# A change to a kernel

A Trainium2 kernel in raw Bass. Each change is traced through the code before it is run; then its result is given, and at the end why.

## The inputs

From the reference program:

~~~python
kernel_name = 'mk_macaron_d1_jaxref_r8_7745a9'
~~~

The reference program's inputs, by name, type and shape:

~~~text
L0_attn_x: float32 [8, 1024, 128]
L0_attn_Wq: float32 [128, 128]
L0_attn_bq: float32 [128]
L0_attn_Wk: float32 [128, 128]
L0_attn_bk: float32 [128]
L0_attn_Wv: float32 [128, 128]
L0_attn_bv: float32 [128]
L0_attn_Wo: float32 [128, 128]
L0_attn_bo: float32 [128]
L0_ffn_wqkv: float32 [2, 128, 1536]
L0_ffn_q_scale: float32 [2, 64]
L0_ffn_k_scale: float32 [2, 64]
L0_ffn_wo: float32 [2, 512, 128]
L0_ffn_ln_g: float32 [2, 128]
L0_ffn_ln_b: float32 [2, 128]
L0_ffn_w1: float32 [2, 128, 682]
L0_ffn_b1: float32 [2, 682]
L0_ffn_w2: float32 [2, 341, 128]
L0_ffn_b2: float32 [2, 128]
~~~

## The kernel

This version passes the check below. Parts that the changes do not touch are left out, as marked.

~~~python
from contextlib import ExitStack
import numpy as np
import concourse.bass as bass
from concourse import mybir
F32 = mybir.dt.float32
BF16 = mybir.dt.bfloat16
ACT = mybir.ActivationFunctionType
ALU = mybir.AluOpType
AX_X = mybir.AxisListType.X
P = 128
HEADS, DH, WIN = 8, 64, 64
INNER = HEADS * DH
HALF = P // 2
DEPTH = 2
HID = int(P * 4 * 2 / 3)
HID_CHUNKS = [(c, min(P, HID - c)) for c in range(0, HID, P)]
GROUP = 4
GCOLS = GROUP * P
QK_SCALE = 8.0
MASKED = -1e30
HD1 = DH + 1
BANK = 512
KT = WIN + P
def rotary_tables(n):
    half = np.arange(0, DH, 2, dtype=np.float32)
# ... lines 26 to 31 left out
    cos, sin = np.cos(freqs), np.sin(freqs)
# ... lines 33 to 46 left out
def macaron(nc, x_in, wq_in, bq_in, wk_in, bk_in, wv_in, bv_in, wo_in, bo_in,
            wqkv_in, qs_in, ks_in, fwo_in, lng_in, lnb_in, w1_in, b1_in, w2_in, b2_in,
            rot_in, mask_in, id_in, out):
    B, N, D = x_in.shape
    MT = N // P
# ... lines 52 to 55 left out
    with ExitStack() as whole:
        def keep(name, shape, dt=F32):
            return whole.enter_context(nc.sbuf_tensor(name, shape, dt))
        X = keep("X", [P, NT, D])
        Y = keep("Y", [P, NT, D])
        ident = keep("ident", [P, P])
        neg_half = keep("neg_half", [P, 16])
        ones_row = keep("ones_row", [1, P])
        psum = whole.enter_context(nc.psum_tensor("psum", [P, 8 * BANK], F32))
# ... lines 65 to 69 left out
        def bank(i, lo=0, hi=BANK, rows=slice(0, P)):
            return psum[rows, i * BANK + lo:i * BANK + hi]
# ... lines 72 to 82 left out
def wait(engine, semaphore, value):
    if value is not None and not (isinstance(value, int) and value <= 0):
        engine.wait_ge(semaphore, value)
def load_and_constants(nc, sems, X, ident, neg_half, ones_row, x_rows, id_in, B, MT):
    with ExitStack() as ctx:
# ... lines 88 to 91 left out
        def _(sp):
            for b in range(B):
                sp.dma_start(X[:, b * MT:(b + 1) * MT, :], x_rows[b]).then_inc(loaded, 16)
            sp.dma_start(ident[:], id_in).then_inc(loaded, 16)
            sp.wait_ge(loaded, 16 * (B + 1))
        @block.vector
        def _(dve):
            nc.vector.memset(neg_half[:], -0.5).then_inc(consts, 1)
            nc.vector.memset(ones_row[:], 1.0).then_inc(consts, 1)
            dve.wait_ge(consts, 2)
def layer_norm(nc, sems, name, src, dst, neg_half, B, MT):
    with ExitStack() as ctx:
# ... lines 104 to 118 left out
        def _(dve):
# ... lines 120 to 129 left out
            def normalise(b):
                dve.wait_ge(rstd_done, b + 1)
                for m in range(MT):
                    nc.vector.tensor_scalar(dst[:, b * MT + m, :], src[:, b * MT + m, :],
                                            mean_var[:, b % 2, m, 0:1], rstd[:, b % 2, m:m + 1],
                                            ALU.subtract, ALU.mult).then_inc(normed, 1)
# ... lines 136 to 141 left out
def add_half(nc, sems, name, X, Y, B, MT, out_rows):
    with ExitStack() as ctx:
# ... lines 144 to 147 left out
        def _(dve):
            for b in range(B):
                xs, ys = (t[:, b * MT:(b + 1) * MT, :].rearrange("p m d -> p (m d)") for t in (X, Y))
                nc.vector.scalar_tensor_tensor(out=xs, in0=ys, scalar=0.5, in1=xs, op0=ALU.mult,
                                               op1=ALU.add).then_inc(added, 1)
# ... lines 153 to 160 left out
def feed_forward(nc, sems, call, Y, ident, neg_half, ones_row, psum, bank, B, MT,
# ... lines 162 to 166 left out
    with ExitStack() as ctx:
        sb = lambda n, s, dt=F32: ctx.enter_context(nc.sbuf_tensor(f"{name}{call}_{n}", s, dt))
        sem = lambda n: sems(f"{name}_{n}")
        wqkv = sb("wqkv", [P, 3 * INNER])
        wo = sb("wo", [P, INNER // P, P])
        w1 = sb("w1", [P, 2 * HID])
        w1g = sb("w1g", [P, 2 * HID])
        w2 = sb("w2", [P, len(HID_CHUNKS), P])
        b1 = sb("b1", [P, 2, len(HID_CHUNKS)])
        b1g = sb("b1g", [P, 2, len(HID_CHUNKS)])
        b2 = sb("b2", [1, P])
# ... lines 178 to 181 left out
        cos = sb("cos", [P, MT, 2, DH])
        sin = sb("sin", [P, MT, 2, DH])
        mask32 = sb("mask32", [P, 2, BANK])
        mask = sb("mask", [P, 2, BANK], BF16)
        zero_row = sb("zero_row", [1, HALF])
        ident16 = sb("ident16", [P, P], BF16)
        ystage = sb("ystage", [P, 4, P])
        hT = sb("hT", [P, MT * P + 1])
        sq = sb("sq", [P, 2 * INNER])
# ... lines 191 to 193 left out
        qkn = sb("qkn", [P, 2 * INNER])
        qk_cos = sb("qk_cos", [P, 2 * INNER])
        qk_sin = sb("qk_sin", [P, 2 * INNER])
        qkr = sb("qkr", [P, 2 * INNER])
        qT = sb("qT", [P, 2, 4, P])
        kT = sb("kT", [P, 2, 4, KT])
        v = sb("v", [P, 4, HEADS, HD1])
        vprev = sb("vprev", [P, 4, HEADS, HD1])
        neg_max = sb("neg_max", [P, HEADS])
        shifted = sb("shifted", [P, HEADS * P])
        probs = sb("probs", [P, HEADS * P])
        probsT = sb("probsT", [P, HEADS * P])
        rsum = sb("rsum", [P, HEADS])
        o = sb("o", [P, INNER])
        oT = sb("oT", [P, INNER])
        x1 = sb("x1", [P, MT, 3, HALF])
        stats = sb("stats", [P, GROUP, 6])
        half_even, mean, half_diff, half_diff_sq, spread, spread_eps = (
            sb(n, [P, GROUP]) for n in ("half_even", "mean", "half_diff", "half_diff_sq", "spread", "spread_eps"))
        var_eps = sb("var_eps", [P, GROUP])
        rstd = sb("rstd", [P, GROUP])
        z = sb("z", [P, GROUP, P])
        zT = sb("zT", [P, GCOLS])
# ... lines 217 to 229 stand in the diff
         var_ready eps_ready rstd_ready z_ready zT_psum zT_ready ag_psum gate_ready hid_ready
         mlp_ready y_ready""".split())
        W_DMAS = 9 + 4 * 0 + 2 * len(HID_CHUNKS)
        staged = [sem(f"staged{i}") for i in range(4)]
        vprev_ready = [sem(f"vprev_ready{i}") for i in range(4)]
        layer_over = sem("layer_over")
        x1_shifted = [sem(f"x1_shifted{i}") for i in range(2)]
        heads = lambda t: t.rearrange("p (h d) -> p h d", d=DH)
        FIRST, LAST = -3, NT + 3
        def layers(engine, start, slot, over=None):
            with engine.Fori(DEPTH * call, DEPTH * call + DEPTH) as l:
                start(l)
                def at(s, b, j):
                    def tile(d):
                        if b is None:
                            n = s + d
                            if not 0 <= n < NT:
                                return None
                            return Tile(n, l * NT + n, l * (NT // GROUP) + n // GROUP, l * B + n // MT, n % MT)
                        n = j + d
                        return Tile(b * MT + n, l * NT + b * MT + n,
                                    l * (NT // GROUP) + b * (MT // GROUP) + n // GROUP,
                                    l * B + b + n // MT, n % MT)
                    return tile
                for s in range(FIRST, MT):
                    slot(s % GROUP, at(s, None, None))
                with engine.Fori(1, B - 1) as b:
                    for j in range(MT):
                        slot(j % GROUP, at(None, b, j))
                for s in range(NT - MT, LAST):
                    slot(s % GROUP, at(s, None, None))
                engine.wait_ge(y_ready, (l + 1) * (NT // GROUP))
                if over is not None:
                    engine.sem_inc(over, 1)
        def before(t, k, times=1):
            local = t.row + 1 - k if isinstance(t.row, int) else 1
            return None if local <= 0 else times * (t.n + 1 - k)
        def group_before(t, k, times=1):
            local = t.row // GROUP + 1 - k if isinstance(t.row, int) else 1
            return None if local <= 0 else times * (t.g + 1 - k)
        block = ctx.enter_context(nc.Block())
        @block.sync
        def _(sp):
            sp.dma_start(rot[:], rot_in.rearrange("t (m p) d -> p t m d", p=P)).then_inc(consts_in, 16)
            sp.dma_start(mask32[:], mask_in.rearrange("t p c -> p t c")).then_inc(consts_in, 16)
            def start(l):
# ... lines 276 to 278 left out
                sp.dma_start(wqkv[:], wqkv_in[bass.ds(l - DEPTH * call, 1)].rearrange("o d n -> d (o n)")).then_inc(w_in, 16)
                sp.dma_start(wo[:], wo_in[bass.ds(l - DEPTH * call, 1)].rearrange("o (c p) n -> p (o c) n", p=P)).then_inc(w_in, 16)
# ... lines 281 to 288 left out
                sp.dma_start(b2[:], row(b2_in)).then_inc(w_in, 16)
                sp.dma_start(lng[:], row(lng_in).rearrange("o p -> p o")).then_inc(w_in, 16)
                sp.dma_start(lnb[:], row(lnb_in).rearrange("o p -> p o")).then_inc(w_in, 16)
            def slot(phase, tile):
                if t := tile(3):
                    row = t.row if isinstance(t.row, int) else sp.snap(t.row)
                    wait(sp, staged_T, before(t, 4))
                    sp.dma_start(ystage[:, t.m % 4, :], Y[:, bass.ds(row, 1), :]
                                 .rearrange("p o d -> p (o d)")).then_inc(staged[t.m % 4], 16)
                if t := tile(-1):
                    wait(sp, x1_ready, before(t, 0))
                    sp.dma_start(x1[1:P, t.m, 1, :], x1[0:P - 1, t.m, 2, :]).then_inc(x1_shifted[t.m // GROUP], 16)
                    if t.m:
                        sp.dma_start(x1[0:1, t.m, 1, :], x1[P - 1:P, t.m - 1, 2, :]).then_inc(x1_shifted[t.m // GROUP], 16)
                    else:
                        sp.dma_start(x1[0:1, 0, 1, :], zero_row[:]).then_inc(x1_shifted[t.m // GROUP], 16)
                if t := tile(2):
                    wait(sp, v_ready, before(t, 0))
                    sp.dma_start(vprev[WIN:P, t.m % 4], v[0:WIN, t.m % 4]).then_inc(vprev_ready[t.m % 4], 16)
                    lo = v[WIN:P, (t.m - 1) % 4] if t.m else v[0:WIN, 0]
                    sp.dma_start(vprev[0:WIN, t.m % 4], lo).then_inc(vprev_ready[t.m % 4], 16)
# ... lines 310 to 312 left out
        def _(pool):
            def slot(phase, tile):
                if phase == 1 and (t := tile(-5)):
                    pool.wait_ge(eps_ready, t.g + 1)
                    nc.gpsimd.tensor_tensor(rstd[:], var_eps[:], neg_half[:, 0:GROUP], ALU.pow).then_inc(rstd_ready, 1)
                if t := tile(2):
                    wait(pool, floor_ready, before(t, 0))
                    wait(pool, qkn_ready, before(t, 1))
                    nc.gpsimd.tensor_tensor(rnorm[:], ssq_floor[:], neg_half[:], ALU.pow).then_inc(rnorm_ready, 1)
                    wait(pool, qkn_ready, before(t, 0))
                    wait(pool, qkr_ready, before(t, 1))
                    x = qkn[:].rearrange("p (t h e d) -> p t h e d", t=2, h=HEADS, e=2)
                    y = qk_sin[:].rearrange("p (t h e d) -> p t h e d", t=2, h=HEADS, e=2)
                    s = sin[:, t.m].rearrange("p t (e d) -> p t e d", e=2)
                    for e in range(2):
                        nc.gpsimd.tensor_tensor(
                            y[:, :, :, e, :], x[:, :, :, 1 - e, :],
                            s[:, :, e, :].unsqueeze(2).to_broadcast([P, 2, HEADS, DH // 2]),
                            ALU.mult).then_inc(sin_ready, 1)
            def start(l):
                pool.wait_ge(tables_ready, 4 * l + 4)
            layers(pool, start, slot)
        @block.scalar
        def _(act):
            def start(l):
                act.wait_ge(b1_ready, 2 * l + 2)
            def slot(phase, tile):
                if phase == 2 and (t := tile(-6)):
                    act.wait_ge(zT_psum, t.g + 1)
                    wait(act, ag_psum, group_before(t, 1, 3))
# ... lines 343 to 358 stand in the diff
                        act.wait_ge(shifted_ready, 2 * t.n + i + 1)
# ... lines 360 to 378 stand in the diff
                    nc.scalar.copy(qT[:, t.m % 2].rearrange("p c n -> p (c n)"), bank(5)).then_inc(qkT_ready, 1)
# ... lines 380 to 391 stand in the diff
            nc.vector.memset(v[:, :, :, DH:HD1], 1.0).then_inc(consts_done, 1)
            nc.vector.memset(hT[HALF:P, 0:1], 0.0).then_inc(consts_done, 1)
            nc.vector.memset(zero_row[:], 0.0).then_inc(consts_done, 1)
            nc.vector.tensor_copy(ident16[:], ident[:]).then_inc(consts_done, 1)
            dve.wait_ge(consts_in, 32 * call + 32)
            nc.vector.tensor_copy(mask[:], mask32[:]).then_inc(consts_done, 1)
            def start(l):
                dve.wait_ge(scales_in, 32 * (l + 1))
                for t in range(2):
                    nc.vector.tensor_tensor(cos[:, :, t, :], rot[:, t], qks[:, t:t + 1, :].to_broadcast([P, MT, DH]),
                                            ALU.mult).then_inc(tables_ready, 1)
                for e in range(2):
                    for t in range(2):
                        lo, other = e * (DH // 2), (1 - e) * (DH // 2)
                        ins = nc.vector.tensor_tensor(
                            sin[:, :, t, lo:lo + DH // 2], rot[:, 2 + t, :, lo:lo + DH // 2],
                            qks[:, t:t + 1, other:other + DH // 2].to_broadcast([P, MT, DH // 2]), ALU.mult)
                        if e == 1:
                            ins.then_inc(tables_ready, 1)
                dve.wait_ge(w_in, 16 * 15 * (l + 1))
                nc.vector.tensor_scalar(w1g[:], w1[:], lng[:, 0:1], None, ALU.mult).then_inc(w1g_ready, 1)
                dve.wait_ge(b1_psum, l + 1)
                pb = bank(7, 0, 6).rearrange("p (h c) -> p h c", h=2)
                nc.vector.tensor_tensor(b1g[:, :, 0:2], b1[:, :, 0:2], pb[:, :, 0:2], ALU.add).then_inc(b1_ready, 1)
                last = HID_CHUNKS[-1][1]
# ... lines 417 to 422 stand in the diff
                    h = lambda k: x1[:, m0 + k, 0:2, :].rearrange("p a d -> p (a d)")
                    for k in range(GROUP):
                        nc.vector.bn_stats(stats[:, k, :], h(k)).then_inc(stats_ready, 1)
                    dve.wait_ge(stats_ready, GROUP * (t.g + 1))
                    me, se, mo, so = (stats[:, :, i] for i in (1, 2, 4, 5))
                    nc.vector.tensor_scalar(half_even[:], me, 0.5, None, ALU.mult).then_inc(var_ready, 1)
                    nc.vector.tensor_tensor(spread[:], se, so, ALU.add).then_inc(var_ready, 1)
                    dve.wait_ge(var_ready, 6 * t.g + 2)
                    nc.vector.scalar_tensor_tensor(out=mean[:], in0=mo, scalar=0.5, in1=half_even[:],
                                                   op0=ALU.mult, op1=ALU.add).then_inc(var_ready, 1)
                    nc.vector.scalar_tensor_tensor(out=half_diff[:], in0=mo, scalar=-0.5, in1=half_even[:],
                                                   op0=ALU.mult, op1=ALU.add).then_inc(var_ready, 1)
                    nc.vector.tensor_scalar(spread_eps[:], spread[:], 1.0 / P, 1e-5, ALU.mult, ALU.add).then_inc(var_ready, 1)
                    dve.wait_ge(var_ready, 6 * t.g + 5)
                    nc.vector.tensor_tensor(half_diff_sq[:], half_diff[:], half_diff[:], ALU.mult).then_inc(var_ready, 1)
                    dve.wait_ge(var_ready, 6 * t.g + 6)
                    nc.vector.tensor_tensor(var_eps[:], half_diff_sq[:], spread_eps[:], ALU.add).then_inc(eps_ready, 1)
                    wait(dve, zT_psum, group_before(t, 1))
                    dve.wait_ge(rstd_ready, t.g + 1)
                    for k in range(GROUP):
                        nc.vector.tensor_scalar(z[:, k, :], h(k), mean[:, k:k + 1], rstd[:, k:k + 1],
                                                ALU.subtract, ALU.mult).then_inc(z_ready, 1)
                if phase == 2 and (t := tile(-6)):
                    for c, (lo, size) in enumerate(HID_CHUNKS):
# ... lines 447 to 474 stand in the diff
                        dve.wait_ge(y_ready, t.g - 1)
                    nc.vector.tensor_tensor(
# ... lines 477 to 487 stand in the diff
                                            ALU.add).then_inc(ssq_ready, 1)
                    wait(dve, ssq_ready, before(t, 0))
                    wait(dve, rnorm_ready, before(t, 1))
                    nc.vector.tensor_scalar_max(ssq_floor[:], ssq[:], 1e-24).then_inc(floor_ready, 1)
                if t := tile(0):
                    wait(dve, pv_ready, before(t, 0))
                    wait(dve, o_ready, before(t, 1, 2))
                    for i, bk in enumerate((7, 2)):
                        pv = bank(bk, 0, 4 * HD1).rearrange("p (h d) -> p h d", d=HD1)
                        nc.vector.reciprocal(rsum[:, 4 * i:4 * i + 4], pv[:, :, DH]).then_inc(rsum_ready, 1)
                    dve.wait_ge(rsum_ready, 2 * t.n + 2)
                    wait(dve, oT_psum, before(t, 1))
                    for i, bk in enumerate((7, 2)):
                        pv = bank(bk, 0, 4 * HD1).rearrange("p (h d) -> p h d", d=HD1)
                        nc.vector.tensor_tensor(
                            heads(o[:])[:, 4 * i:4 * i + 4, :], pv[:, :, 0:DH],
                            rsum[:, 4 * i:4 * i + 4].unsqueeze(2).to_broadcast([P, 4, DH]),
                            ALU.mult).then_inc(o_ready, 1)
                if t := tile(2):
                    wait(dve, rnorm_ready, before(t, 0))
                    wait(dve, sin_ready, before(t, 1, 2))
                    wait(dve, cos_ready, before(t, 1))
# ... lines 510 to 522 stand in the diff
            def start(l):
                pe.wait_ge(w_in, 16 * 15 * (l + 1))
                for half in range(2):
                    for c, (lo, size) in enumerate(HID_CHUNKS):
                        col = half * 3 + c
                        last = nc.tensor.matmul(bank(7, col, col + 1, slice(0, size)),
                                                w1[:, half * HID + lo:half * HID + lo + size], lnb[:, 0:1],
                                                start=True, stop=True)
                last.then_inc(b1_psum, 1)
# ... lines 532 to 641 stand in the diff
    N = MT * P
    with ExitStack() as ctx:
        sb = lambda n, s, dt=F32: ctx.enter_context(nc.sbuf_tensor(f"att_{n}", s, dt))
        sem = lambda n: sems(f"att_{n}")
        ys_in = [sem(f"ys_in{i}") for i in range(2)]
        w = sb("w", [P, 4, P])
        bias = sb("bias", [P, 3])
        bo = sb("bo", [1, P])
        bo_all = sb("bo_all", [P, P])
        ys = sb("ys", [P, 2, MT, P])
        xT = sb("xT", [P, N])
        qkvT = sb("qkvT", [P, 3, N])
        vo = sb("vo", [P, MT, P + 1])
        th_half = sb("th_half", [P, 2, N])
        th_full = sb("th_full", [P, 2, N])
        mix = sb("mix", [P, N])
# ... lines 658 to 660 left out
        probs = sb("probs", [P, 2, N])
        probsT = sb("probsT", [P, 2, N])
        rsum = sb("rsum", [P, 2])
        o = sb("o", [P, 2, P])
        (w_in, bo_psum, bo_ready, xT_psum, xT_ready, proj_psum, proj_ready, vo_psum, vo_ready,
         ones_done, scores_ready, half_ready, full_ready, mix_ready, theta_ready, top_ready, bias_ready,
         probs_ready, pT_psum, pT_ready, out_psum, rsum_ready, o_ready, obo_ready, x_ready) = map(
            sem, """w_in bo_psum bo_ready xT_psum xT_ready proj_psum proj_ready vo_psum vo_ready
            ones_done scores_ready half_ready full_ready mix_ready theta_ready top_ready bias_ready
            probs_ready pT_psum pT_ready out_psum rsum_ready o_ready obo_ready x_ready""".split())
# ... lines 671 to 676 left out
        def _(sp):
# ... lines 678 to 684 left out
            with sp.Fori(0, B // 2 - 1) as b2:
                for b in range(2):
                    row = sp.snap((b2 * 2 + b + 2) * MT)
                    wait(sp, xT_psum, 4 * b2 + 2 * b + 2)
                    sp.dma_start(ys[:, b], Y[:, bass.ds(row, MT), :]).then_inc(ys_in[b], 16)
        @block.tensor
        def _(pe):
            wait(pe, w_in, 16 * 8)
            nc.tensor.matmul(bank(7, 0, P), ones_row[:], bo[:], start=True, stop=True).then_inc(bo_psum, 1)
            wait(pe, bo_ready, 1)
            wait(pe, ones_done, 1)
            for b2 in pairs(pe):
                for par in range(2):
                    n = b2 * 2 + par
                    wait(pe, ys_in[par], 16 * (b2 + 1))
                    for i in range(2):
                        wait(pe, x_ready, 8 * n)
                        for m in range(4 * i, 4 * i + 4):
                            last = nc.tensor.transpose(bank(i, (m % 4) * P, (m % 4 + 1) * P), ys[:, par, m, :], ident[:])
                        last.then_inc(xT_psum, 1)
                    wait(pe, xT_ready, 2 * n + 2)
                    for i in range(3):
                        for half in range(2):
                            bk = (2 * i + half) % 6
                            last = nc.tensor.matmul(bank(bk), w[:, i, :], xT[:, half * BANK:(half + 1) * BANK],
                                                    start=True, stop=True)
                            last.then_inc(proj_psum, 1)
                    wait(pe, proj_ready, 6 * n + 6)
                    for i in range(2):
                        for m in range(4 * i, 4 * i + 4):
                            last = nc.tensor.matmul(bank(4 + i, (m % 4) * P, (m % 4 + 1) * P),
                                                    qkvT[:, 2, m * P:(m + 1) * P], w[:, 3, :], start=True, stop=True)
                        last.then_inc(vo_psum, 1)
                    wait(pe, vo_ready, 2 * n + 2)
                    def scores(m):
                        k = n * MT + m
                        wait(pe, theta_ready, k - 1)
                        wait(pe, full_ready, k - 1)
                        for half in range(2):
                            last = nc.tensor.matmul(bank(2 * (m % 2) + half), qkvT[:, 0, m * P:(m + 1) * P],
                                                    qkvT[:, 1, half * BANK:(half + 1) * BANK], start=True, stop=True)
                        last.then_inc(scores_ready, 1)
                    def weigh(m):
                        k = n * MT + m
                        wait(pe, probs_ready, k + 1)
                        for i in range(2):
                            wait(pe, pT_ready, 2 * k)
                            for c in range(4 * i, 4 * i + 4):
                                last = nc.tensor.transpose(bank(4 + i, (c % 4) * P, (c % 4 + 1) * P),
                                                           probs[:, m % 2, c * P:(c + 1) * P], ident[:])
                            last.then_inc(pT_psum, 1)
                    def product(m):
                        k = n * MT + m
                        wait(pe, pT_ready, 2 * k + 2)
                        wait(pe, o_ready, k - 1)
                        for c in range(MT):
                            last = nc.tensor.matmul(bank(6 + m % 2, 0, P + 1), probsT[:, m % 2, c * P:(c + 1) * P],
                                                    vo[:, c, :], start=(c == 0), stop=(c == MT - 1))
                        last.then_inc(out_psum, 1)
# ... lines 744 to 753 left out
        def _(act):
            for b2 in pairs(act):
                for par in range(2):
                    n = b2 * 2 + par
                    for i in range(2):
                        wait(act, xT_psum, 2 * n + i + 1)
                        wait(act, proj_psum, 6 * n)
                        nc.scalar.copy(xT[:, i * BANK:(i + 1) * BANK], bank(i)).then_inc(xT_ready, 1)
                    for m in range(MT + 1):
                        if m < MT:
                            k = n * MT + m
                            s = wide(bank, 2 * (m % 2))
                            wait(act, scores_ready, k + 1)
# ... lines 767 to 769 left out
                        if m >= 1:
# ... lines 771 to 774 left out
                            nc.scalar.activation(probs[:, q, :], theta[:, q, :], ACT.Exp, bias=bias_top[:, q:q + 1],
                                                 scale=0.1).then_inc(probs_ready, 1)
# ... lines 777 to 855 left out
~~~

## The check

Each version is built for the chip and then run in the instruction-level simulator with its race detector on. The run must end, and the outputs must be finite and agree with the reference within bounds. A version can fail by a data race, a semaphore race, a deadlock, NaN or inf, wrong values, a read of memory that it has not written, or a refusal by the build. The simulator fills memory that was never written with NaN and refuses most reads of bytes that still belong to an earlier tile.

## Change 1, to the kernel above

~~~diff
--- before.py
+++ after.py
@@ -217,13 +217,13 @@
         gate = sb("gate", [P, 2, GCOLS])
         hid = sb("hid", [P, len(HID_CHUNKS), GCOLS])
         (consts_in, consts_done, w_in, scales_in, w_ready, b1_psum, tables_ready, w1g_ready, b1_ready,
-         staged_T, hT_ready, qkv_ready, sq_ready, v_ready, ssq_ready, floor_ready,
+         staged_T, hT_ready, qk_psum, qkv_ready, sq_ready, v_ready, ssq_ready, floor_ready,
          rnorm_ready, qkn_ready, cos_ready, sin_ready, qkr_ready, qkT_psum, qkT_ready,
          scores_ready, max_ready, shifted_ready, probs_ready, probsT_psum, probsT_ready,
          pv_ready, rsum_ready, o_ready, oT_psum, oT_ready, attn_ready, x1_ready,
          stats_ready, var_ready, eps_ready, rstd_ready, z_ready, zT_psum, zT_ready, ag_psum,
          gate_ready, hid_ready, mlp_ready, y_ready) = map(sem, """consts_in consts_done w_in scales_in
-         w_ready b1_psum tables_ready w1g_ready b1_ready staged_T hT_ready qkv_ready sq_ready
+         w_ready b1_psum tables_ready w1g_ready b1_ready staged_T hT_ready qk_psum qkv_ready sq_ready
          v_ready ssq_ready floor_ready rnorm_ready qkn_ready cos_ready sin_ready qkr_ready
          qkT_psum qkT_ready scores_ready max_ready shifted_ready probs_ready probsT_psum probsT_ready
          pv_ready rsum_ready o_ready oT_psum oT_ready attn_ready x1_ready stats_ready
@@ -343,16 +343,12 @@
                     nc.scalar.copy(zT[:], bank(5)).then_inc(zT_ready, 1)
                     for c, (lo, size) in enumerate(HID_CHUNKS):
                         act.wait_ge(ag_psum, 3 * t.g + c + 1)
-                        if c >= 2:
-                            act.wait_ge(hid_ready, 3 * t.g + c - 1)
-                        else:
-                            wait(act, hid_ready, group_before(t, 1, 3))
-                        nc.scalar.activation(gate[0:size, c % 2, :], bank(6 if c % 2 == 0 else 4, rows=slice(0, size)),
+                        wait(act, hid_ready, 3 * t.g + c - 1 if c >= 2 else group_before(t, 1, 3))
+                        nc.scalar.activation(gate[0:size, c % 2, :], bank(6, rows=slice(0, size)),
                                              ACT.Gelu, bias=b1g[0:size, 1, c:c + 1]).then_inc(gate_ready, 1)
                 if t := tile(-1):
-                    wait(act, oT_psum, before(t, 0))
-                    wait(act, attn_ready, before(t, 1))
-                    nc.scalar.copy(oT[:], bank(5)).then_inc(oT_ready, 1)
+                    if not (phase == 2 and tile(-6)):
+                        out_of_heads(t)
                 if t := tile(0):
                     for i in range(2):
                         cols = slice(i * BANK, (i + 1) * BANK)
@@ -360,19 +356,22 @@
                         wait(act, probsT_psum, before(t, 1, 2))
                         nc.scalar.activation(probs[:, cols], shifted[:, cols], ACT.Exp).then_inc(probs_ready, 1)
                 if t := tile(2):
-                    wait(act, qkv_ready, before(t, 0))
+                    wait(act, qk_psum, before(t, 0))
                     wait(act, ssq_ready, before(t, 1))
                     nc.scalar.activation(sq[:], psum[:, 0:2 * BANK], ACT.Square).then_inc(sq_ready, 1)
+                    wait(act, qkv_ready, before(t, 0))
                     wait(act, pv_ready, before(t, 4))
                     if u := tile(-1):
                         act.wait_ge(vprev_ready[u.m % 4], 32 * (u.g + 1))
                     nc.scalar.copy(v[:, t.m % 4, :, 0:DH], heads(bank(2))).then_inc(v_ready, 1)
-                if t := tile(3):
-                    wait(act, staged_T, before(t, 0))
-                    wait(act, qkv_ready, before(t, MT - 1))
-                    nc.scalar.copy(hT[0:HALF, t.m * P:(t.m + 1) * P], bank(7, 384, 512, slice(0, HALF))).then_inc(hT_ready, 1)
-                    nc.scalar.copy(hT[HALF:P, t.m * P + 1:(t.m + 1) * P + 1],
-                                   bank(7, 384, 512, slice(HALF, P))).then_inc(hT_ready, 1)
+                if phase == 2 and tile(-6) and (t := tile(-1)):
+                    out_of_heads(t)
+                if t := tile(0):
+                    for i in range(2):
+                        cols = slice(i * BANK, (i + 1) * BANK)
+                        act.wait_ge(probsT_psum, 2 * t.n + i + 1)
+                        wait(act, pv_ready, before(t, 1))
+                        nc.scalar.copy(probsT[:, cols], bank(3 + i)).then_inc(probsT_ready, 1)
                 if t := tile(1):
                     wait(act, qkT_psum, before(t, 0))
                     wait(act, scores_ready, before(t, 1))
@@ -380,12 +379,16 @@
                     src = bank(6).rearrange("p (c n) -> p c n", n=P)
                     nc.scalar.copy(kT[:, t.m % 2, :, WIN:KT], src).then_inc(qkT_ready, 1)
                     nc.scalar.copy(kT[:, (t.m + 1) % 2, :, 0:WIN], src[:, :, WIN:P]).then_inc(qkT_ready, 1)
-                if t := tile(0):
-                    for i in range(2):
-                        cols = slice(i * BANK, (i + 1) * BANK)
-                        act.wait_ge(probsT_psum, 2 * t.n + i + 1)
-                        wait(act, pv_ready, before(t, 1))
-                        nc.scalar.copy(probsT[:, cols], bank(3 + i)).then_inc(probsT_ready, 1)
+                if t := tile(3):
+                    wait(act, staged_T, before(t, 0))
+                    wait(act, qkv_ready, before(t, MT - 1))
+                    nc.scalar.copy(hT[0:HALF, t.m * P:(t.m + 1) * P], bank(7, 384, 512, slice(0, HALF))).then_inc(hT_ready, 1)
+                    nc.scalar.copy(hT[HALF:P, t.m * P + 1:(t.m + 1) * P + 1],
+                                   bank(7, 384, 512, slice(HALF, P))).then_inc(hT_ready, 1)
+            def out_of_heads(t):
+                wait(act, oT_psum, before(t, 0))
+                wait(act, attn_ready, before(t, 1))
+                nc.scalar.copy(oT[:], bank(5)).then_inc(oT_ready, 1)
             layers(act, start, slot)
         @block.vector
         def _(dve):
@@ -417,6 +420,20 @@
                 nc.vector.tensor_tensor(b1g[0:last, :, 2:3], b1[0:last, :, 2:3], pb[0:last, :, 2:3],
                                         ALU.add).then_inc(b1_ready, 1)
             def slot(phase, tile):
+                if t := tile(0):
+                    for i in range(2):
+                        cols = slice(i * BANK, (i + 1) * BANK)
+                        s = bank(3 + i).rearrange("p (h k) -> p h k", k=P)
+                        wait(dve, scores_ready, before(t, 0))
+                        wait(dve, shifted_ready, 2 * t.n + i if i else before(t, 1, 2))
+                        nc.vector.tensor_reduce(neg_max[:, 4 * i:4 * i + 4], s, AX_X, ALU.max,
+                                                negate=True).then_inc(max_ready, 1)
+                        dve.wait_ge(max_ready, 2 * t.n + i + 1)
+                        wait(dve, probs_ready, before(t, 1, 2))
+                        nc.vector.tensor_tensor(
+                            shifted[:, cols].rearrange("p (h k) -> p h k", k=P), s,
+                            neg_max[:, 4 * i:4 * i + 4].unsqueeze(2).to_broadcast([P, 4, P]),
+                            ALU.add).then_inc(shifted_ready, 1)
                 if phase == 1 and (t := tile(-5)):
                     m0 = t.m
                     dve.wait_ge(x1_shifted[t.m // GROUP], 32 * GROUP * (t.b + 1))
@@ -447,28 +464,28 @@
                         dve.wait_ge(gate_ready, 3 * t.g + c + 1)
                         wait(dve, mlp_ready, group_before(t, 1))
                         nc.vector.scalar_tensor_tensor(
-                            out=hid[0:size, c, :], in0=bank(5 if c % 2 == 0 else 3, rows=slice(0, size)),
+                            out=hid[0:size, c, :], in0=bank(5, rows=slice(0, size)),
                             scalar=b1g[0:size, 0, c:c + 1], in1=gate[0:size, c % 2, :],
                             op0=ALU.add, op1=ALU.mult).then_inc(hid_ready, 1)
+                if t := tile(1):
+                    wait(dve, qkn_ready, before(t, 0))
+                    wait(dve, qkr_ready, before(t, 1))
+                    nc.vector.tensor_tensor(
+                        qk_cos[:].rearrange("p (t h d) -> p t h d", t=2, d=DH),
+                        qkn[:].rearrange("p (t h d) -> p t h d", t=2, d=DH),
+                        cos[:, t.m].unsqueeze(2).to_broadcast([P, 2, HEADS, DH]),
+                        ALU.mult).then_inc(cos_ready, 1)
+                if t := tile(1):
+                    wait(dve, sin_ready, before(t, 0, 2))
+                    wait(dve, cos_ready, before(t, 0))
+                    wait(dve, qkT_psum, before(t, 1))
+                    nc.vector.tensor_tensor(qkr[:], qk_cos[:], qk_sin[:], ALU.add).then_inc(qkr_ready, 1)
+                if phase == 2 and (t := tile(-6)):
                     dve.wait_ge(mlp_ready, t.g + 1)
                     nc.vector.tensor_tensor(
                         Y[:, bass.ds(t.row, GROUP), :].rearrange("p m (a d) -> p m a d", a=2),
                         bank(5).rearrange("p (m a d) -> p m a d", m=GROUP, a=2),
                         x1[:, t.m:t.m + GROUP, 0:3:2, :], ALU.add).then_inc(y_ready, 1)
-                if t := tile(0):
-                    for i in range(2):
-                        cols = slice(i * BANK, (i + 1) * BANK)
-                        s = bank(3 + i).rearrange("p (h k) -> p h k", k=P)
-                        wait(dve, scores_ready, before(t, 0))
-                        wait(dve, shifted_ready, 2 * t.n + i if i else before(t, 1, 2))
-                        nc.vector.tensor_reduce(neg_max[:, 4 * i:4 * i + 4], s, AX_X, ALU.max,
-                                                negate=True).then_inc(max_ready, 1)
-                        dve.wait_ge(max_ready, 2 * t.n + i + 1)
-                        wait(dve, probs_ready, before(t, 1, 2))
-                        nc.vector.tensor_tensor(
-                            shifted[:, cols].rearrange("p (h k) -> p h k", k=P), s,
-                            neg_max[:, 4 * i:4 * i + 4].unsqueeze(2).to_broadcast([P, 4, P]),
-                            ALU.add).then_inc(shifted_ready, 1)
                 if t := tile(-1):
                     wait(dve, attn_ready, before(t, 0))
                     if not (isinstance(t.row, int) and t.row < MT):
@@ -477,11 +494,6 @@
                         x1[:, t.m, 0:3:2, :], bank(6, 0, P).rearrange("p (a d) -> p a d", a=2),
                         Y[:, bass.ds(t.row, 1), :].rearrange("p o (a d) -> p (o a) d", a=2),
                         ALU.add).then_inc(x1_ready, 1)
-                if t := tile(1):
-                    wait(dve, sin_ready, before(t, 0, 2))
-                    wait(dve, cos_ready, before(t, 0))
-                    wait(dve, qkT_psum, before(t, 1))
-                    nc.vector.tensor_tensor(qkr[:], qk_cos[:], qk_sin[:], ALU.add).then_inc(qkr_ready, 1)
                 if t := tile(2):
                     wait(dve, sq_ready, before(t, 0))
                     nc.vector.tensor_reduce(ssq[:], sq[:].rearrange("p (h d) -> p h d", d=DH), AX_X,
@@ -510,13 +522,6 @@
                     nc.vector.tensor_tensor(heads(qkn[:]), heads(psum[:, 0:2 * BANK]),
                                             rnorm[:].unsqueeze(2).to_broadcast([P, 16, DH]),
                                             ALU.mult).then_inc(qkn_ready, 1)
-                    wait(dve, qkn_ready, before(t, 0))
-                    wait(dve, qkr_ready, before(t, 1))
-                    nc.vector.tensor_tensor(
-                        qk_cos[:].rearrange("p (t h d) -> p t h d", t=2, d=DH),
-                        qkn[:].rearrange("p (t h d) -> p t h d", t=2, d=DH),
-                        cos[:, t.m].unsqueeze(2).to_broadcast([P, 2, HEADS, DH]),
-                        ALU.mult).then_inc(cos_ready, 1)
             layers(dve, start, slot)
         @block.tensor
         def _(pe):
@@ -532,110 +537,148 @@
                 pe.wait_ge(b1_ready, 2 * l + 2)
                 pe.wait_ge(w1g_ready, l + 1)
                 pe.wait_ge(consts_done, 5 * call + 5)
+            def mlp_transpose(t, tile):
+                pe.wait_ge(z_ready, GROUP * (t.g + 1))
+                if u := tile(0):
+                    wait(pe, qkT_ready, before(u, 0, 3))
+                if u := tile(-2):
+                    wait(pe, x1_ready, before(u, 0))
+                for k in range(GROUP):
+                    last = nc.tensor.transpose(bank(5, k * P, (k + 1) * P), z[:, k, :], ident[:])
+                last.then_inc(zT_psum, 1)
+            def mlp_first(t, c):
+                lo, size = HID_CHUNKS[c]
+                if c == 0:
+                    pe.wait_ge(zT_ready, t.g + 1)
+                else:
+                    pe.wait_ge(hid_ready, 3 * t.g + c)
+                for half in range(2):
+                    last = nc.tensor.matmul(bank(5 + half, rows=slice(0, size)),
+                                            w1g[:, half * HID + lo:half * HID + lo + size], zT[:],
+                                            start=True, stop=True)
+                last.then_inc(ag_psum, 1)
+            def mlp_second(t):
+                pe.wait_ge(hid_ready, 3 * t.g + 3)
+                for k in range(GROUP):
+                    o_ = bank(5, k * P, (k + 1) * P)
+                    nc.tensor.matmul(o_, ones_row[:], b2[:], start=True, stop=False)
+                    for c, (lo, size) in enumerate(HID_CHUNKS):
+                        last = nc.tensor.matmul(o_, hid[0:size, c, k * P:(k + 1) * P], w2[0:size, c, :],
+                                                start=False, stop=(c == len(HID_CHUNKS) - 1))
+                last.then_inc(mlp_ready, 1)
+            def scores(t):
+                wait(pe, qkT_ready, before(t, 0, 3))
+                wait(pe, probsT_ready, before(t, 1, 2))
+                for i in range(2):
+                    nc.tensor.matmul(bank(3 + i), ident16[:], mask[:, 1 if t.m else 0, :],
+                                     start=True, stop=False, skip_group_check=True)
+                lo = 0 if t.m else WIN
+                for hh in range(4):
+                    for i in range(2):
+                        rows = slice(DH * i, DH * i + DH)
+                        q = qT[rows, t.m % 2, hh, :]
+                        k = kT[rows, t.m % 2, hh, :]
+                        nc.tensor.matmul(bank(3 + i, hh * P + lo, (hh + 1) * P, slice(0, WIN)), q[:, 0:WIN],
+                                         k[:, lo:P], start=False, stop=True, skip_group_check=True)
+                        last = nc.tensor.matmul(bank(3 + i, hh * P, (hh + 1) * P, slice(WIN, P)), q[:, WIN:P],
+                                                k[:, WIN:KT], start=False, stop=True, skip_group_check=True)
+                last.then_inc(scores_ready, 1)
+            def heads_transpose(t):
+                wait(pe, o_ready, before(t, 0, 2))
+                for c in range(INNER // P):
+                    last = nc.tensor.transpose(bank(5, c * P, (c + 1) * P), o[:, c * P:(c + 1) * P], ident[:])
+                last.then_inc(oT_psum, 1)
+            def project_qk(t):
+                wait(pe, hT_ready, before(t, 0, 2))
+                wait(pe, qkn_ready, before(t, 1))
+                for i in range(2):
+                    last = nc.tensor.matmul(bank(i), hT[:, t.m * P:(t.m + 1) * P],
+                                            wqkv[:, i * INNER:(i + 1) * INNER], start=True, stop=True)
+                last.then_inc(qk_psum, 1)
+            def project_v(t, u):
+                wait(pe, v_ready, before(t, 1))
+                if u:
+                    wait(pe, o_ready, before(u, 0, 2))
+                nc.tensor.matmul(bank(2), hT[:, t.m * P:(t.m + 1) * P], wqkv[:, 2 * INNER:3 * INNER],
+                                 start=True, stop=True).then_inc(qkv_ready, 1)
+            def project_out(t):
+                wait(pe, oT_ready, before(t, 0))
+                for c in range(INNER // P):
+                    last = nc.tensor.matmul(bank(6, 0, P), oT[:, c * P:(c + 1) * P], wo[:, c, :],
+                                            start=(c == 0), stop=(c == INNER // P - 1))
+                last.then_inc(attn_ready, 1)
+            def tokens_transpose(t):
+                pe.wait_ge(staged[t.m % 4], 16 * (t.g + 1))
+                wait(pe, hT_ready, before(t, 1, 2))
+                nc.tensor.transpose(bank(7, 384, 512), ystage[:, t.m % 4, :], ident[:]).then_inc(staged_T, 1)
+            def weights_transpose(t):
+                for i in range(2):
+                    pe.wait_ge(probs_ready, 2 * t.n + i + 1)
+                    for c in range(4 * i, 4 * i + 4):
+                        last = nc.tensor.transpose(bank(3 + i, (c % 4) * P, (c % 4 + 1) * P),
+                                                   probs[:, c * P:(c + 1) * P], ident[:])
+                    last.then_inc(probsT_psum, 1)
+            def rotated_transpose(t, u):
+                wait(pe, qkr_ready, before(t, 0))
+                if u:
+                    wait(pe, x1_ready, before(u, 0))
+                else:
+                    wait(pe, qkT_ready, before(t, 1, 3))
+                for c in range(8):
+                    last = nc.tensor.transpose(bank(5 + c // 4, (c % 4) * P, (c % 4 + 1) * P),
+                                               qkr[:, c * P:(c + 1) * P], ident[:])
+                last.then_inc(qkT_psum, 1)
+            def weigh_values(t):
+                pe.wait_ge(vprev_ready[t.m % 4], 32 * (t.g + 1))
+                wait(pe, o_ready, before(t, 1, 2))
+                pe.wait_ge(probsT_ready, 2 * t.n + 2)
+                for h in range(HEADS):
+                    at_h = (h % 2) * BANK + (h // 2) * P
+                    col = (h % 4) * HD1
+                    lo = 0 if t.m else WIN
+                    bk = (7, 2)[h // 4]
+                    nc.tensor.matmul(bank(bk, col, col + HD1, slice(WIN, P)),
+                                     probsT[:, at_h + WIN:at_h + P], v[:, t.m % 4, h, :],
+                                     start=True, stop=True)
+                    last = nc.tensor.matmul(bank(bk, col, col + HD1, slice(0, WIN)),
+                                            probsT[lo:P, at_h:at_h + WIN], vprev[lo:P, t.m % 4, h, :],
+                                            start=True, stop=True)
+                last.then_inc(pv_ready, 1)
             def slot(phase, tile):
-                if phase == 2 and (t := tile(-6)):
-                    pe.wait_ge(z_ready, GROUP * (t.g + 1))
-                    if u := tile(0):
-                        wait(pe, qkT_ready, before(u, 0, 3))
-                    if u := tile(-2):
-                        wait(pe, x1_ready, before(u, 0))
-                    for k in range(GROUP):
-                        last = nc.tensor.transpose(bank(5, k * P, (k + 1) * P), z[:, k, :], ident[:])
-                    last.then_inc(zT_psum, 1)
-                    pe.wait_ge(zT_ready, t.g + 1)
-                    for c, (lo, size) in enumerate(HID_CHUNKS):
-                        if c == 2:
-                            pe.wait_ge(hid_ready, 3 * t.g + 1)
-                        for half, bk in enumerate((5, 6) if c % 2 == 0 else (3, 4)):
-                            last = nc.tensor.matmul(bank(bk, rows=slice(0, size)),
-                                                    w1g[:, half * HID + lo:half * HID + lo + size], zT[:],
-                                                    start=True, stop=True)
-                        last.then_inc(ag_psum, 1)
-                    pe.wait_ge(hid_ready, 3 * t.g + 3)
-                    for k in range(GROUP):
-                        o_ = bank(5, k * P, (k + 1) * P)
-                        nc.tensor.matmul(o_, ones_row[:], b2[:], start=True, stop=False)
-                        for c, (lo, size) in enumerate(HID_CHUNKS):
-                            last = nc.tensor.matmul(o_, hid[0:size, c, k * P:(k + 1) * P], w2[0:size, c, :],
-                                                    start=False, stop=(c == len(HID_CHUNKS) - 1))
-                    last.then_inc(mlp_ready, 1)
-                if t := tile(0):
-                    wait(pe, qkT_ready, before(t, 0, 3))
-                    wait(pe, probsT_ready, before(t, 1, 2))
-                    for i in range(2):
-                        nc.tensor.matmul(bank(3 + i), ident16[:], mask[:, 1 if t.m else 0, :],
-                                         start=True, stop=False, skip_group_check=True)
-                    lo = 0 if t.m else WIN
-                    for hh in range(4):
-                        for i in range(2):
-                            h = 2 * hh + i
-                            rows = slice(DH * (h % 2), DH * (h % 2) + DH)
-                            q = qT[rows, t.m % 2, h // 2, :]
-                            k = kT[rows, t.m % 2, h // 2, :]
-                            nc.tensor.matmul(bank(3 + i, hh * P + lo, (hh + 1) * P, slice(0, WIN)), q[:, 0:WIN],
-                                             k[:, lo:P], start=False, stop=True, skip_group_check=True)
-                            last = nc.tensor.matmul(bank(3 + i, hh * P, (hh + 1) * P, slice(WIN, P)), q[:, WIN:P],
-                                                    k[:, WIN:KT], start=False, stop=True, skip_group_check=True)
-                    last.then_inc(scores_ready, 1)
-                if t := tile(-1):
-                    if phase == 2 and (u := tile(-6)):
-                        pe.wait_ge(y_ready, u.g + 1)
-                    wait(pe, o_ready, before(t, 0, 2))
-                    for c in range(INNER // P):
-                        last = nc.tensor.transpose(bank(5, c * P, (c + 1) * P), o[:, c * P:(c + 1) * P], ident[:])
-                    last.then_inc(oT_psum, 1)
-                if t := tile(2):
-                    wait(pe, hT_ready, before(t, 0, 2))
-                    wait(pe, qkn_ready, before(t, 1))
-                    wait(pe, v_ready, before(t, 1))
-                    if (u := tile(-1)):
-                        wait(pe, o_ready, before(u, 0, 2))
-                    for i in range(3):
-                        last = nc.tensor.matmul(bank(i), hT[:, t.m * P:(t.m + 1) * P],
-                                                wqkv[:, i * INNER:(i + 1) * INNER], start=True, stop=True)
-                    last.then_inc(qkv_ready, 1)
-                if t := tile(-1):
-                    wait(pe, oT_ready, before(t, 0))
-                    for c in range(INNER // P):
-                        last = nc.tensor.matmul(bank(6, 0, P), oT[:, c * P:(c + 1) * P], wo[:, c, :],
-                                                start=(c == 0), stop=(c == INNER // P - 1))
-                    last.then_inc(attn_ready, 1)
-                if t := tile(3):
-                    pe.wait_ge(staged[t.m % 4], 16 * (t.g + 1))
-                    wait(pe, hT_ready, before(t, 1, 2))
-                    nc.tensor.transpose(bank(7, 384, 512), ystage[:, t.m % 4, :], ident[:]).then_inc(staged_T, 1)
-                if t := tile(1):
-                    wait(pe, qkr_ready, before(t, 0))
-                    if (u := tile(-1)):
-                        wait(pe, x1_ready, before(u, 0))
-                    else:
-                        wait(pe, qkT_ready, before(t, 1, 3))
-                    for c in range(8):
-                        last = nc.tensor.transpose(bank(5 + c // 4, (c % 4) * P, (c % 4 + 1) * P),
-                                                   qkr[:, c * P:(c + 1) * P], ident[:])
-                    last.then_inc(qkT_psum, 1)
-                if t := tile(0):
-                    for i in range(2):
-                        pe.wait_ge(probs_ready, 2 * t.n + i + 1)
-                        for c in range(4 * i, 4 * i + 4):
-                            last = nc.tensor.transpose(bank(3 + i, (c % 4) * P, (c % 4 + 1) * P),
-                                                       probs[:, c * P:(c + 1) * P], ident[:])
-                        last.then_inc(probsT_psum, 1)
-                    pe.wait_ge(vprev_ready[t.m % 4], 32 * (t.g + 1))
-                    wait(pe, o_ready, before(t, 1, 2))
-                    pe.wait_ge(probsT_ready, 2 * t.n + 2)
-                    for h in range(HEADS):
-                        at_h = (h % 2) * BANK + (h // 2) * P
-                        col = (h % 4) * HD1
-                        lo = 0 if t.m else WIN
-                        bk = (7, 2)[h // 4]
-                        nc.tensor.matmul(bank(bk, col, col + HD1, slice(WIN, P)),
-                                         probsT[:, at_h + WIN:at_h + P], v[:, t.m % 4, h, :],
-                                         start=True, stop=True)
-                        last = nc.tensor.matmul(bank(bk, col, col + HD1, slice(0, WIN)),
-                                                probsT[lo:P, at_h:at_h + WIN], vprev[lo:P, t.m % 4, h, :],
-                                                start=True, stop=True)
-                    last.then_inc(pv_ready, 1)
+                mlp = tile(-6) if phase == 2 else None
+                done, now, soon, next_, last_ = tile(-1), tile(0), tile(1), tile(2), tile(3)
+                if mlp:
+                    mlp_transpose(mlp, tile)
+                if now:
+                    scores(now)
+                if mlp:
+                    mlp_first(mlp, 0)
+                elif done:
+                    heads_transpose(done)
+                if next_:
+                    project_qk(next_)
+                if mlp:
+                    mlp_first(mlp, 1)
+                if next_:
+                    project_v(next_, done)
+                if last_:
+                    tokens_transpose(last_)
+                if mlp:
+                    mlp_first(mlp, 2)
+                    mlp_second(mlp)
+                    if done:
+                        pe.wait_ge(y_ready, mlp.g + 1)
+                        heads_transpose(done)
+                if done:
+                    project_out(done)
+                if now:
+                    weights_transpose(now)
+                if soon:
+                    rotated_transpose(soon, done)
+                if now:
+                    if next_:
+                        pe.wait_ge(v_ready, next_.n + 1)
+                    weigh_values(now)
             layers(pe, start, slot)
 def attention(nc, sems, X, Y, ident, ones_row, bank, B, MT, wq_in, bq_in, wk_in, bk_in, wv_in, bv_in,
               wo_in, bo_in):
~~~

### Trace

1. Hunks in order.
- Semaphores: adds `qk_psum`.
- ACT MLP: gate always from bank 6; the oT copy becomes `out_of_heads`, issued early when no MLP runs, after the v copy when it does.
- ACT tile(2): Square waits `qk_psum`, the v copy waits `qkv_ready`; new order is probsT copies, qT/kT copies, hT copies of tile(3).
- DVE: max/shift of tile(0) moves to the slot's head; `hid` always from bank 5; `qk_cos` moves from tile(2) to tile(1); `qkr` moves before the Y write.
- PE: stages become functions; the MLP uses banks 5, 6 only and is interleaved; qk and v projections split; `tokens_transpose` moves before `project_out`; `weigh_values` gains a `v_ready` wait.

2. Names. The tuple and the string both gain `qk_psum` after `hT_ready`, so the pairs stay aligned. `out_of_heads` is defined before `layers(act, ...)` calls `slot`. The merged `wait(act, hid_ready, 3 * t.g + c - 1 ...)` gives 3g+1 for c=2, positive, as before. In `scores`, h%2=i and h//2=hh give the same slices. No new buffer, no new operand kind.

3. Does `qkn` stay readable for the moved `qk_cos`? DVE slot s now reads `qkn` of tile s+1 (written at the end of slot s-1) after `wait(dve, qkn_ready, before(t, 0))`. The write of `qkn` for t=s+2 keeps `wait(dve, cos_ready, before(t, 1))` = t.n, counting cos of tile s+1, issued earlier in the same slot. Met, and it orders the overwrite. `qk_cos` overwrite waits `qkr_ready` of the previous tile; `qkr` waits `cos_ready` of its own. Pool reads are untouched. Closed.

4. Deadlock in a non-MLP slot? ACT order: oT(s-1), Exp(s), Square, v copy(s+2), probsT(s), qkT(s+1), hT(s+3). PE order: scores, heads_transpose, qk, v, tokens, project_out, weights_transpose, rotated, weigh. ACT v copy needs `project_v`, issued early. probsT needs `weights_transpose`, which needs Exp, earlier on ACT. `rotated_transpose` needs `x1_ready` of s-1, which DVE gives after `attn_ready` from `project_out`, earlier on PE. `weigh_values` needs `v_ready` s+3 and probsT, both earlier on ACT than qkT. hT(s+3) is needed by `project_qk` in slot s+1. No cycle.

5. Deadlock in an MLP slot (phase 2, s=6 first)? ACT: zT, Gelu 0, 1, 2, then Exp(s), Square, v copy, oT. Gelu 1 needs `mlp_first(1)`, behind `project_qk(8)`, which waits hT and `qkn_ready` from slot 5. Gelu 2 needs `mlp_first(2)`, behind `project_v` (`v_ready` 8, `o_ready` of tile 5, both slot 5) and `tokens_transpose(9)` (hT of tile 8, slot 5). DVE's `shifted` for tile 6 waits `probs_ready` of tile 5, not of tile 6, then `hid` 0..2, cos, qkr, Y. PE's `heads_transpose` waits `y_ready`, which DVE gives before it needs `attn_ready`. The chain ends.

6. Banks 5, 6 reuse in the MLP. `mlp_first(c)` waits `hid_ready >= 3g+c`; `hid` c-1 read bank 5 and waited on the gate that read bank 6. For g=0: c=1 waits 1, c=2 waits 2, `mlp_second` waits 3. `mlp_first(0)` waits `zT_ready`, and `mlp_transpose` waited `qkT_ready` of tile s and `x1_ready` of s-2, the last readers of banks 5, 6. `project_out` on bank 6 follows the wait at 3g+3. `heads_transpose` in a non-MLP slot follows `scores`' wait on `qkT_ready`. Slot 7 after an MLP slot: the Y read of bank 5 was waited in slot 6. All ordered.

7. Banks 0, 1, 2. `project_qk(t)` waits `qkn_ready` of t-1, which follows Square of t-1 through ssq and rnorm. `project_v` waits `v_ready` and `o_ready` of `done`. The added `pe.wait_ge(v_ready, next_.n + 1)` holds the pv write to bank 2 behind the v copy. DVE's read of banks 0, 1 for `qkn` follows Square through `sq_ready`. Closed.

8. Bank 7: is DVE's read of pv ordered against PE's token transpose and ACT's hT read? DVE in slot s reads `bank(7, 0, 260)` for tile s (reciprocal, then `o`). `tokens_transpose(s+4)` in slot s+1 writes columns 384:512; before it `project_v(s+3, done=s)` waits `o_ready` 2(s+1). While `next_` exists whenever `last_` does, that closes the PE write against DVE. With `done` absent (slots -3..0) no pv has been written within the layer.

9. Bank 7 again, the moved hT copy. In the old code ACT copied hT(s+3) before qkT(s+1) and before probsT(s), and PE's pv matmuls waited `probsT_ready >= 2s+2`, so the bank-7 read lay ahead of the increments PE waited on. Now ACT runs probsT(s), qkT(s+1), hT(s+3) last. Slot 0: PE `weigh_values(0)` waits `vprev_ready`, `probsT_ready >= 2`, `v_ready >= 3`, then writes `bank(7, 0..260)` on partitions 0:128 for heads 0..3. ACT's hT(3) copies read `bank(7, 384, 512)` on partitions 0:64 and 64:128. They wait `staged_T >= 4` and `qkv_ready`, neither tied to `pv_ready`. PE waits `hT_ready` for tile 3 only in slot 1, at `project_qk(3)`. So ACT's read and PE's write to bank 7 have no order either way.

10. Timing of that pair. PE does `rotated_transpose(1)`, increments `qkT_psum`, and starts `weigh_values(0)` once probsT is done. ACT then does three qkT copies and the hT copies, while PE writes bank 7 and, after `pv_ready`, DVE reads bank 7 columns 0:260. DVE's wait is `pv_ready`; ACT's hT read is also unordered against it. The Trainium skill page "PSUM — Partial Sum Buffer" states that two engines on one bank and quadrant collide even at disjoint columns, reads against reads included, and that PSUM is to be guarded by bank and quadrant. The same pair recurs in every slot where tile(0) and tile(3) exist, in the middle batches and up to s=NT-4.

11. Was the old code equally exposed? Old DVE read of pv(s) came after `pv_ready`, after probsT(s), after hT(s+3) on ACT's queue. The new order removes exactly that chain, and no wait replaces it.

12. Banks 3, 4. With the MLP out of them, `scores` waits `probsT_ready` of s-1, `weights_transpose` waits Exp, which waits `shifted`. ACT's probsT write waits `pv_ready` of s-1. Ordered. `hT` overwrite keeps its `qkv_ready` wait, which `project_v`, the last hT reader, increments.

13. Weighing. Counts agree, no wait cycle appears, and banks 0 to 6 are ordered. The fault is bank 7: hT copy on ACT against the pv matmuls on PE and the pv reads on DVE, unordered from slot 0 of the first layer. The bytes are disjoint, so values may stay right, but the check counts a PSUM bank conflict as a data race. The forecast is a data race.

Verdict before the run: it fails with a data race (chance of passing: 22 in 100).

### Result

The version failed with a data race.

~~~text
PsumBankConflict: PSUM bank conflict (core 0): Activation READ(psum) and the earlier PE WRITE(psum) both use PSUM bank 7, partitions 0-31, and nothing orders them: the earlier instruction is PE instruction #69 and engine Activation is only synchronized with PE instructions through #61.
Prior Instruction I-3904 :  PE Matmult out=[dt.float32@psum_set+3779:[[4096, 64], [1, 65]]] in=[dt.float32@ffn0_vprev_set+133315:[[2080, 64], [1, 65]], dt.float32@ffn0_probsT_set+66176:[[1024, 64], [1, 64]]] start_tensor_calc=True stop_tensor_calc=True tile_size=(64, 64) tile_position=(64, 0) 
Current Instruction I-1105 : ACT TensorCopy wait:S[ffn_staged_T]>=R[Activation_tmp_1102] out=[dt.float32@ffn0_hT_set+384:[[1025, 64], [1, 128]]] in=[dt.float32@psum_set+3968:[[4096, 64], [1, 128]]]  update:S[ffn_hT_ready]++1
~~~

## Why change 1 failed

Another version passed the same check. Against the failing version:

~~~diff
--- before.py
+++ after.py
@@ -366,6 +366,12 @@
                     nc.scalar.copy(v[:, t.m % 4, :, 0:DH], heads(bank(2))).then_inc(v_ready, 1)
                 if phase == 2 and tile(-6) and (t := tile(-1)):
                     out_of_heads(t)
+                if t := tile(3):
+                    wait(act, staged_T, before(t, 0))
+                    wait(act, qkv_ready, before(t, MT - 1))
+                    nc.scalar.copy(hT[0:HALF, t.m * P:(t.m + 1) * P], bank(7, 384, 512, slice(0, HALF))).then_inc(hT_ready, 1)
+                    nc.scalar.copy(hT[HALF:P, t.m * P + 1:(t.m + 1) * P + 1],
+                                   bank(7, 384, 512, slice(HALF, P))).then_inc(hT_ready, 1)
                 if t := tile(0):
                     for i in range(2):
                         cols = slice(i * BANK, (i + 1) * BANK)
@@ -379,12 +385,6 @@
                     src = bank(6).rearrange("p (c n) -> p c n", n=P)
                     nc.scalar.copy(kT[:, t.m % 2, :, WIN:KT], src).then_inc(qkT_ready, 1)
                     nc.scalar.copy(kT[:, (t.m + 1) % 2, :, 0:WIN], src[:, :, WIN:P]).then_inc(qkT_ready, 1)
-                if t := tile(3):
-                    wait(act, staged_T, before(t, 0))
-                    wait(act, qkv_ready, before(t, MT - 1))
-                    nc.scalar.copy(hT[0:HALF, t.m * P:(t.m + 1) * P], bank(7, 384, 512, slice(0, HALF))).then_inc(hT_ready, 1)
-                    nc.scalar.copy(hT[HALF:P, t.m * P + 1:(t.m + 1) * P + 1],
-                                   bank(7, 384, 512, slice(HALF, P))).then_inc(hT_ready, 1)
             def out_of_heads(t):
                 wait(act, oT_psum, before(t, 0))
                 wait(act, attn_ready, before(t, 1))
~~~

The change put the `hT` copies of `tile(3)`, which read `bank(7, 384, 512, ...)`, last in ACT's slot. The message's offsets name the pair. The PE output 3779 = 7·512 + 3·65 is head 3 of `weigh_values`, and `vprev` at 133315 = 64·2080 + 195 gives `lo = WIN`, tile 0. The ACT input 3968 = 7·512 + 384, with `hT` column 384, is tile 3. Counting PE instructions from `start` through slot 0 (6+1+4+12+38) makes #61 the last transpose before `qkT_psum`, the furthest PE increment that ACT has waited on, and #69 the eighth pv matmul. PE waits on `hT_ready` for tile 3 first in slot 1.

In the original kernel these copies stood ahead of the `probsT` copies on ACT, so `pe.wait_ge(probsT_ready, 2 * t.n + 2)` held the pv matmuls behind them. Both hunks of the repair restore that place. This restores a real order, carried by ACT's queue, which the Trainium skill page "PSUM — Partial Sum Buffer" calls strict FIFO. It also orders DVE's pv reads behind the copies, through `pv_ready`.

The rule stands in that page and in the message: two engines must not use one bank and quadrant unordered, even at disjoint columns. A chip would be harmed when they overlap (not run): that page reports status 1004 and mostly wrong data for a colliding reader.

The trace in hindsight. Step 9 decided it, naming the reported pair in slot 0. Two statements are false. Step 8, "`next_` exists whenever `last_` does": in slot -3 `tile(3)` is tile 0 and `tile(2)` is None; harmless, since no pv of the layer is written yet. Step 9, "They wait `staged_T >= 4` and `qkv_ready`": the `hT` row of 1025 gives MT = 8, so `before(t, MT - 1)` has local 3+1-7 = -3 and no wait is issued; the message shows `staged_T` alone. The second pair of step 10, ACT against DVE's pv reads, is absent from the passing version. That pass supports steps 3, 5 to 7 and 12 for the simulator only; step 4 traced the ACT order that the repair changes.

To carry over. When blocks are reordered on one engine's queue, list for each moved PSUM access the later increments on that queue that other engines waited on, and check by bank and quadrant, not by column, that every other user of the bank is still ordered against it.
